# Layernorm of x regrouped to four batches a pass in the attention phase, with its loads, statistics buffers and semaphore counts

A Trainium2 kernel in raw Bass, reviewed for correctness before it was run.

## The reference

~~~python
import numpy as np
import jax
import jax.numpy as jnp
def _softmax(x, axis=-1):
    return jax.nn.softmax(x, axis=axis)
def _gelu(x):
    return jax.nn.gelu(x, approximate=True)
def _silu(x):
    return jax.nn.silu(x)
def _sigmoid(x):
    return jax.nn.sigmoid(x)
def _layernorm(x, axis=-1, eps=1e-05):
    m = jnp.mean(x, axis=axis, keepdims=True)
    v = jnp.var(x, axis=axis, keepdims=True)
    return (x - m) / jnp.sqrt(v + eps)
def _scatter_add(tgt, idx, src, axis=0):
    return tgt.at[idx].add(src)
def _segment_sum(src, seg, n):
    return jax.ops.segment_sum(src, seg, n)
kernel_name = 'mk_flamingo_gated_d1_seqx_r4_f06d11'
def setup_inputs(seed: int=0):
    np.random.seed(seed)
    _w = jnp.asarray
    def _rec_inputs():
        import jax
        import jax.numpy as jnp
        _rk = jax.random.key(seed)
        x = -0.0003929 + 0.9999 * jax.random.normal(jax.random.fold_in(_rk, 1), (128, 128, 256), jnp.float32)
        _lenS = 128 - jax.random.randint(jax.random.fold_in(_rk, 7), (128,), 0, max(1, 128 // 4) + 1, jnp.int32)
        _lenS2 = 128 - jax.random.randint(jax.random.fold_in(_rk, 8), (128,), 0, max(1, 128 // 4) + 1, jnp.int32)
        _ctx_768P = jax.random.normal(jax.random.fold_in(_rk, 11), (128, 16, 192), jnp.float32)
        _ctx_768c = jax.random.dirichlet(jax.random.fold_in(_rk, 511), 0.3 * jnp.ones((16,), jnp.float32), (128, 128))
        _ctx_768t = jnp.einsum('bsk,bkd->bsd', _ctx_768c, _ctx_768P)
        _ctx_768t = _ctx_768t * jax.lax.rsqrt(jnp.mean(jnp.square(_ctx_768t)) + 1e-12) * 0.953939
        ctx_768 = 0.00095986 + 0.999812 * (_ctx_768t + 0.3 * jax.random.normal(jax.random.fold_in(_rk, 611), (128, 128, 192), jnp.float32))
        _validS = jnp.arange(128)[None, :] < _lenS[:, None]
        _validS2 = jnp.arange(128)[None, :] < _lenS2[:, None]
        _causal = jnp.tril(jnp.ones((128, 128), dtype=bool))
        mask_BxS2_bf1 = jnp.ones((128, 128), dtype=bool)
        _g = jax.random.normal(jax.random.fold_in(_rk, 9001), (2, 1), jnp.float32)
        _g = jnp.sign(_g) * jnp.maximum(jnp.abs(_g), 1.0) + (_g == 0) * 1.0
        g_xattn = _g[0]
        g_ffn = _g[1]
        return (x, ctx_768, mask_BxS2_bf1, g_xattn, g_ffn)
    x, ctx_768, mask_BxS2_bf1, g_xattn, g_ffn = _rec_inputs()
    def _L0_xattn_setup():
        import jax, jax.numpy as jnp
        import numpy as np
        DIM = 256
        CTX_DIM = 192
        HEADS = 16
        key = jax.random.key(seed)
        ks = jax.random.split(key, 7)
        B, N, M = (4, 1024, 64)
        x = jax.random.normal(ks[0], (B, N, DIM), dtype=jnp.float32)
        context = jax.random.normal(ks[1], (B, M, CTX_DIM), dtype=jnp.float32)
        context_mask = jnp.ones((B, M), dtype=bool)
        s_d = 1.0 / np.sqrt(DIM)
        s_c = 1.0 / np.sqrt(CTX_DIM)
        Wq = jax.random.normal(ks[2], (DIM, DIM), dtype=jnp.float32) * s_d
        Wk = jax.random.normal(ks[3], (CTX_DIM, DIM), dtype=jnp.float32) * s_c
        Wv = jax.random.normal(ks[4], (CTX_DIM, DIM), dtype=jnp.float32) * s_c
        Wo = jax.random.normal(ks[5], (DIM, DIM), dtype=jnp.float32) * s_d
        return {'x': x, 'context': context, 'context_mask': context_mask, 'Wq': Wq, 'Wk': Wk, 'Wv': Wv, 'Wo': Wo}
    _L0_xattn_all = _L0_xattn_setup()
    _L0_xattn_in = {k: v for k, v in _L0_xattn_all.items() if k in ('Wq', 'Wk', 'Wv', 'Wo')}
    del _L0_xattn_all
    def _L0_ffn_setup():
        import jax, jax.numpy as jnp
        import numpy as np
        EMB = 256
        FF = 4 * EMB
        def _ternary(w):
            scale = jnp.maximum(jnp.mean(jnp.abs(w)), 1e-08)
            w_t = jnp.clip(jnp.round(w / scale), -1.0, 1.0)
            return w + jax.lax.stop_gradient(w_t - w)
        key = jax.random.key(seed)
        kx, k1, k2, kb1, kb2 = jax.random.split(key, 5)
        x = jax.random.normal(kx, (4, 512, EMB), dtype=jnp.float32)
        lim1 = 1.0 / np.sqrt(EMB)
        lim2 = 1.0 / np.sqrt(FF)
        W1 = jax.random.uniform(k1, (FF, EMB), jnp.float32, -lim1, lim1)
        b1 = jax.random.uniform(kb1, (FF,), jnp.float32, -lim1, lim1)
        W2 = jax.random.uniform(k2, (EMB, FF), jnp.float32, -lim2, lim2)
        b2 = jax.random.uniform(kb2, (EMB,), jnp.float32, -lim2, lim2)
        return {'x': x, 'W1': W1, 'b1': b1, 'W2': W2, 'b2': b2}
    _L0_ffn_all = _L0_ffn_setup()
    _L0_ffn_in = {k: v for k, v in _L0_ffn_all.items() if k in ('W1', 'b1', 'W2', 'b2')}
    del _L0_ffn_all
    return {'x': x, 'ctx_768': ctx_768, 'mask_BxS2_bf1': mask_BxS2_bf1, 'g_xattn': g_xattn, 'g_ffn': g_ffn, 'L0_xattn_Wq': _L0_xattn_in['Wq'], 'L0_xattn_Wk': _L0_xattn_in['Wk'], 'L0_xattn_Wv': _L0_xattn_in['Wv'], 'L0_xattn_Wo': _L0_xattn_in['Wo'], 'L0_ffn_W1': _L0_ffn_in['W1'], 'L0_ffn_b1': _L0_ffn_in['b1'], 'L0_ffn_W2': _L0_ffn_in['W2'], 'L0_ffn_b2': _L0_ffn_in['b2']}
def reference(x, ctx_768, mask_BxS2_bf1, g_xattn, g_ffn, L0_xattn_Wq, L0_xattn_Wk, L0_xattn_Wv, L0_xattn_Wo, L0_ffn_W1, L0_ffn_b1, L0_ffn_W2, L0_ffn_b2):
    import jax
    import jax.numpy as jnp
    def _L0_xattn_ref(x, context, context_mask, Wq, Wk, Wv, Wo):
        import jax, jax.numpy as jnp
        import numpy as np
        DIM = 256
        CTX_DIM = 192
        HEADS = 16
        B, N, _ = x.shape
        M = context.shape[1]
        hd = DIM // HEADS
        scale = hd ** (-0.5)
        q = (x @ Wq).reshape(B, N, HEADS, hd).transpose(0, 2, 1, 3)
        k = (context @ Wk).reshape(B, M, HEADS, hd).transpose(0, 2, 1, 3)
        v = (context @ Wv).reshape(B, M, HEADS, hd).transpose(0, 2, 1, 3)
        scores = jnp.einsum('bhid,bhjd->bhij', q, k) * scale
        max_neg = -jnp.finfo(scores.dtype).max
        scores = jnp.where(context_mask[:, None, None, :], scores, max_neg)
        attn = jax.nn.softmax(scores, axis=-1)
        out = jnp.einsum('bhij,bhjd->bhid', attn, v)
        out = out.transpose(0, 2, 1, 3).reshape(B, N, DIM)
        return out @ Wo
    def _L0_ffn_ref(x, W1, b1, W2, b2):
        import jax, jax.numpy as jnp
        import numpy as np
        EMB = 256
        FF = 4 * EMB
        def _ternary(w):
            scale = jnp.maximum(jnp.mean(jnp.abs(w)), 1e-08)
            w_t = jnp.clip(jnp.round(w / scale), -1.0, 1.0)
            return w + jax.lax.stop_gradient(w_t - w)
        h = jnp.einsum('bsd,fd->bsf', x, _ternary(W1)) + b1
        h = jax.nn.gelu(h, approximate=False)
        out = jnp.einsum('bsf,df->bsd', h, _ternary(W2)) + b2
        return out
    x = x + jnp.tanh(g_xattn[0]) * _L0_xattn_ref(_layernorm(x, axis=-1), ctx_768, mask_BxS2_bf1, L0_xattn_Wq, L0_xattn_Wk, L0_xattn_Wv, L0_xattn_Wo)
    x = x + jnp.tanh(g_ffn[0]) * _L0_ffn_ref(_layernorm(x, axis=-1), L0_ffn_W1, L0_ffn_b1, L0_ffn_W2, L0_ffn_b2)
    return x
_drawn_inputs = setup_inputs
def setup_inputs(seed=0):
    import zlib
    import numpy as np
    out = dict(_drawn_inputs(seed))
    spreads = {}
    factors = {'L0_ffn_b1': 22.894, 'L0_ffn_b2': 64.0}
    for name, (base, spread) in spreads.items():
        noise = np.random.default_rng([zlib.crc32(name.encode()), seed]).standard_normal(out[name].shape)
        drawn = base * np.exp(spread * noise) if base else spread * noise
        out[name] = jnp.asarray(drawn.astype(out[name].dtype))
    for name, factor in factors.items():
        out[name] = (out[name] * factor).astype(out[name].dtype)
    return out
~~~

## The kernel before

This version passed the check below.

Parts that the change does not touch are left out, as marked.

~~~python
from contextlib import ExitStack
import concourse.bass as bass
from concourse import mybir
F32 = mybir.dt.float32
F16 = mybir.dt.float16
BF16 = mybir.dt.bfloat16
I32 = mybir.dt.int32
U8 = mybir.dt.uint8
ACT = mybir.ActivationFunctionType
ALU = mybir.AluOpType
AX = mybir.AxisListType
HEADS = 16
EPS = 1e-5
NEWTON = 3
RSQRT_SEED = float(0x5F3759DF)
LN_PARTS = 5 + 3 * NEWTON
LN_AHEAD = 8
class Group:
    def __init__(self, half, parity):
        self.half, self.parity = half, parity
    def after(self, k):
        s = self.parity + k
        return Group(self.half + s // 2, s % 2)
    @property
    def n(self):
        return self.half * 2 + self.parity
    def batch(self, b):
        return self.half * 4 + (2 * self.parity + b)
def bass_gated_cross_attention_ternary_ffn(
    nc: bass.Bass, x, ctx_in, mask, g_xattn, g_ffn, wq, wk, wv, wo, w1, b1, w2, b2, out
):
    B, S, D = x.shape
    C = ctx_in.shape[2]
    FF = w1.shape[0]
    P = 128
    HD = D // HEADS
    KD = D // P
    C1 = C - P
    T = 2 * S
    NG = B // 2
    UH = 4
    UNITS = HEADS // UH
    VC = 2 * HD + 1
    FB = FF // P
    QB = 4
    NQ = B // QB
    SCALE = float(HD) ** -0.5
    HR = 3 * HD
    SR = HR + 2
    RB = 64
    RK = 34
    MOVES = 4
    MAX_UNIT = 64.0
    LAG = 2
    HBUF = 4
    assert S == P and D == KD * P and 0 < C1 <= P and UH * S == 512 and B % 8 == 0 and FB % HBUF == 0
    x_v = x.rearrange("b s d -> s b d")
    out_v = out.rearrange("b s d -> s b d")
    ctx_v = ctx_in.rearrange("b s c -> s b c")
    with ExitStack() as top:
        def sem(name):
            return top.enter_context(nc.semaphore(name))
        def sb(name, shape, dt, where=top):
            return where.enter_context(nc.sbuf_tensor(name, shape, dt))
        xres = sb("xres", [P, B, D], F32)
        ident = sb("ident", [P, P], F32)
        ident16 = sb("ident16", [P, P], F16)
        ones = sb("ones", [P, P], F32)
        gates = sb("gates", [P, 4], F32)
        stats = sb("stats", [P, QB, 6], F32)
        meanvar = sb("meanvar", [P, QB, 2], F32)
        rstd = sb("rstd", [P, 4, QB], F32)
        wstat = sb("wstat", [P, 8], F32)
        gate_x, gate_f = gates[:, 2:3], gates[:, 3:4]
        one = ExitStack()
        q_rows, k_rows = [None] * 2, [None] * 2
        for p in range(2):
            q_rows[p] = sb(f"q_rows{p}", [P, 2, HEADS, S], F16, one)
            k_rows[p] = sb(f"k_rows{p}", [P, 2, HEADS, S], F16, one)
        wq_sb = sb("wq_sb", [P, KD, D], F32, one)
        wk_sb = sb("wk_sb", [P, 2, D], F32, one)
# ... lines 82 to 86 left out
        ctx_sb = [sb(f"ctx_sb{p}", [P, 2, C], F32, one) for p in range(2)]
        xln = sb("xln", [P, 2, D], F32, one)
        xlnT = sb("xlnT", [P, KD, T], F32, one)
        ctxT = [sb(f"ctxT{p}", [P, 2, T], F32, one) for p in range(2)]
        q16 = [sb(f"q16_{p}", [P, 2, 2, KD, S], F16, one) for p in range(2)]
        k16 = sb("k16", [P, 2, 2, KD, S], F16, one)
        v16 = [sb(f"v16_{p}", [P, 2, HEADS, VC], F16, one) for p in range(2)]
        prob = [sb(f"prob{p}", [P, UH * S], F32, one) for p in range(UNITS)]
        probl = [sb(f"probl{p}", [P, UH * S], F16, one) for p in range(UNITS)]
        wq_raw = prob[0][:].rearrange("p (k n) -> p k n", k=KD)
        wk_raw = prob[1][:].rearrange("p (k n) -> p k n", k=2)
# ... lines 98 to 115 left out
        b2g = sb("b2g", [P, D], F32, two)
        yln = sb("yln", [P, QB, D], F32, two)
        y16 = [sb(f"y16_{p}", [P, 2, KD, QB * S], F16, two) for p in range(2)]
        hid = [sb(f"hid{p}", [P, QB * S], F32, two) for p in range(HBUF)]
        hidl = [sb(f"hidl{p}", [P, QB * S], F16, two) for p in range(HBUF)]
        ystage = [sb(f"ystage{p}", [P, QB, D], F32, two) for p in range(2)]
        two.close()
        bank = [top.enter_context(nc.psum_tensor(f"bank{i}", [P, 512], F32)) for i in range(8)]
# ... lines 124 to 130 left out
        mask_in = sem("mask_in")
        mask_f32 = sem("mask_f32")
        mask_transposed = sem("mask_transposed")
        mask_copied = sem("mask_copied")
        mask_counted = sem("mask_counted")
        mask_set = sem("mask_set")
        masks_picked, v_masked = sem("masks_picked"), sem("v_masked")
        gates_in = sem("gates_in")
        gates_set = sem("gates_set")
        x_in = [sem(f"x_in{p}") for p in range(2)]
        ctx_loaded = [sem(f"ctx_loaded{p}") for p in range(2)]
        ln_step = sem("ln_step")
        ln_ready, ln_done = sem("ln_ready"), sem("ln_done")
        x_transposed, xT_copied = sem("x_transposed"), sem("xT_copied")
        ctx_transposed, ctxT_copied = sem("ctx_transposed"), sem("ctxT_copied")
        q_made, q_high, q_split = sem("q_made"), sem("q_high"), sem("q_split")
        k_made, k_high, k_split = sem("k_made"), sem("k_high"), sem("k_split")
        v_made, v_high, v_split = sem("v_made"), sem("v_high"), sem("v_split")
        q_moved = [sem(f"q_moved{b}") for b in range(2)]
# ... lines 150 to 162 left out
        b2_scaled = sem("b2_scaled")
        y_step, y_ready, y_done = sem("y_step"), sem("y_ready"), sem("y_done")
        y_transposed, y_high, y_split = sem("y_transposed"), sem("y_high"), sem("y_split")
        biased = sem("biased")
# ... lines 167 to 169 left out
        NC_SETS = 3
        def move_parts(sp, g, b, parts, src, dst, moved):
            for r, part in zip((0, HD, 2 * HD, RB), parts):
                sp.dma_start(dst[g.parity][r:r + HD, b], src[:, part, b]).then_inc(moved[b], 16)
        def move_heads(sp, g, b, split, free):
            if free is not None:
                sp.wait_ge(scored, free)
            sp.wait_ge(q_split, split)
            move_parts(sp, g, b, (0, 1, 0, 0), q16[g.parity], q_rows, q_moved)
            sp.wait_ge(k_split, split)
            move_parts(sp, g, b, (0, 0, 1, 0), k16, k_rows, k_moved)
        def move_max(sp, g, b, copied):
            sp.wait_ge(maxT_copied, copied)
            sp.dma_start(q_rows[g.parity][HR:SR, b], smaxT[b][:]).then_inc(max_moved[b], 16)
        def load_x(sp, g):
            sp.dma_start(xres[:, bass.ds(g.batch(0), 2), :], x_v[:, bass.ds(g.batch(0), 2), :]).then_inc(
                x_in[g.parity], 16)
        def load_ctx(sp, g):
            sp.dma_start(ctx_sb[g.parity][:], ctx_v[:, bass.ds(g.batch(0), 2), :]).then_inc(
                ctx_loaded[g.parity], 16)
        def sp_group(sp, g, left):
            first = isinstance(g.half, int) and g.n == 0
            def held(value):
                return value if isinstance(value, int) else sp.snap(value)
            split1, split2 = held(g.n + 2), held(g.n + 3)
            scored_before = None if first else held(2 * UNITS * g.n)
            scored_b0 = held(2 * UNITS * g.n + UNITS)
            max_b1, max_b0 = held(g.batch(1) + 1), held(g.batch(0) + 3)
            x_past = held(2 * (g.n + 3))
            if left >= 4:
                sp.wait_ge(ln_done, x_past)
                load_x(sp, g.after(4))
            if left >= 3:
                sp.wait_ge(ctx_transposed, split1)
                load_ctx(sp, g.after(3))
            if left >= 1:
                move_heads(sp, g.after(1), 1, split1, scored_before)
            move_max(sp, g, 1, max_b1)
            if left >= 2:
                move_heads(sp, g.after(2), 0, split2, scored_b0)
            if left >= 1:
                move_max(sp, g.after(1), 0, max_b0)
        def transpose_x(pe, g, tr_free):
            for busy in tr_free:
                pe.wait_ge(*busy)
            pe.wait_ge(ln_done, 2 * (g.n + 1))
            for k in range(KD):
                for b in range(2):
                    last = pe.transpose(tr_bank[:, k * T + b * S:k * T + (b + 1) * S],
                                        xln[:, b, k * P:(k + 1) * P], ident[:])
            last.then_inc(x_transposed, 1)
            return [(xT_copied, g.n + 1)]
# ... lines 222 to 269 left out
        def transpose_max(pe, g, b, tr_free):
# ... lines 271 to 276 left out
            return [(maxT_copied, n + 1)]
        def scores(pe, g, b, u, rough=None):
            n = g.batch(b) * UNITS + u
            if rough is not None:
# ... lines 281 to 294 left out
        def weigh(pe, g, b, u):
            n = g.batch(b)
            half, c0 = u // 2, u % 2 * UH
            pe.wait_ge(prob_split, n * UNITS + (u + 1))
            if b == 0 and u == 0:
                pe.wait_ge(v_masked, g.n + 1)
# ... lines 301 to 328 left out
        def pe_first(pe):
# ... lines 330 to 334 left out
            g0, g1 = Group(0, 0), Group(0, 1)
            pe.wait_ge(ln_done, 2)
            tr = transpose_x(pe, g0, [])
            pe.wait_ge(weights_in, 16 * 6)
# ... lines 339 to 364 left out
        def pe_group(pe, g, left):
# ... lines 366 to 393 left out
            if not first:
                tr = project_out(pe, g.batch(0) - 1, tr)
            scores(pe, g, 1, 1, (g1, 0, 3) if left >= 1 else None)
            weigh(pe, g, 0, 3)
            if left >= 3:
                tr = transpose_x(pe, g.after(3), tr)
            scores(pe, g, 1, 2, (g1, 1, 0) if left >= 1 else None)
            weigh(pe, g, 1, 0)
            if left >= 1:
                tr = transpose_max(pe, g1, 0, tr)
                if left >= 2:
                    pe.wait_ge(k_split, g.n + 3)
                else:
                    pe.wait_ge(v_split, g.n + 1)
                project_v(pe, g1, 0)
            scores(pe, g, 1, 3, (g1, 1, 1) if left >= 1 else None)
            weigh(pe, g, 1, 1)
            tr = transpose_attn(pe, g.batch(0), 0, tr)
            if left >= 1:
                project_v(pe, g1, 1)
            if left == 0:
                tr = project_out(pe, g.batch(0), tr)
                for u in range(2, UNITS):
                    weigh(pe, g, 1, u)
                tr = transpose_attn(pe, g.batch(1), 1, tr)
                project_out(pe, g.batch(1), tr)
        def apply_x(act, g):
            act.wait_ge(ln_ready, g.n + 1)
            if not (isinstance(g.half, int) and g.n == 0):
                act.wait_ge(x_transposed, g.n)
            for b in range(2):
                act.activation(xln[:, b, :], row_of(g.batch(b)), ACT.Identity, bias=rstd[:, 3, b:b + 1],
                               scale=rstd[:, 1, b:b + 1]).then_inc(ln_done, 1)
        def copy_xT(act, g):
            act.wait_ge(x_transposed, g.n + 1)
            if not (isinstance(g.half, int) and g.n == 0):
                act.wait_ge(q_made, g.n)
            act.copy(xlnT[:].rearrange("p k t -> p (k t)"), tr_bank[:]).then_inc(xT_copied, 1)
        def copy_ctxT(act, g):
            act.wait_ge(ctx_transposed, g.n + 1)
            if not (isinstance(g.half, int) and g.n < 2):
                act.wait_ge(v_made, g.n - 1)
# ... lines 436 to 451 left out
        def high_v(act, g):
            act.wait_ge(v_made, g.n + 1)
            if not (isinstance(g.half, int) and g.n < 2):
                act.wait_ge(weighed, 2 * UNITS * (g.n - 1))
            act.wait_ge(masks_picked, g.n + 1)
            for b in range(2):
# ... lines 458 to 468 left out
        def exponentials(act, g, b, u):
            n = g.batch(b) * UNITS + u
            act.wait_ge(scored, n + 1)
            if not (isinstance(n, int) and n < UNITS):
                act.wait_ge(weighed, n - (UNITS - 1))
            act.activation(prob[u][:], st_bank[u % 2][:], ACT.Exp, bias=0.0,
                           scale=masks[g.parity][:, 2 + b:3 + b]).then_inc(exp_done, 1)
        def copy_attnT(act, n):
            act.wait_ge(attn_transposed, n + 1)
# ... lines 478 to 498 left out
        def act_group(act, g, left):
# ... lines 500 to 503 left out
            if left >= 2:
                copy_ctxT(act, g2)
                high_q(act, g2)
            copy_maxT(act, g, 1)
            exponentials(act, g, 0, 2)
# ... lines 509 to 511 left out
            if left >= 3:
                apply_x(act, g3)
            if left >= 2:
                high_k(act, g2)
            exponentials(act, g, 1, 0)
            exponentials(act, g, 1, 1)
            if left >= 3:
                copy_xT(act, g3)
            exponentials(act, g, 1, 2)
            if left >= 1:
                copy_maxT(act, g1, 0)
            exponentials(act, g, 1, 3)
            copy_attnT(act, g.batch(0))
            if left >= 1:
                high_v(act, g1)
            if left == 0:
                copy_attnT(act, g.batch(1))
        def ln_part(dve, i, rows, step, base, ready):
            n = len(rows)
            half, y, t, shift = (rstd[:, k, 0:n] for k in range(4))
            if i > 0:
                dve.wait_ge(step, base + i)
            if i == 0:
                for b, row in enumerate(rows):
                    last = dve.bn_stats(stats[:, b, :], row)
            elif i == 1:
                dve.tensor_copy(t, stats[:, 0:n, 1])
                for b in range(n):
                    last = dve.bn_aggr(meanvar[:, b, :], stats[:, b, :])
            elif i == 2:
                last = dve.tensor_scalar(t, meanvar[:, 0:n, 1], EPS, None, ALU.add)
            elif i == 3:
                dve.tensor_scalar(y.bitcast(I32), t.bitcast(I32), -0.5, RSQRT_SEED, ALU.mult, ALU.add)
                last = dve.tensor_scalar(half, t, -0.5, None, ALU.mult)
            elif i == LN_PARTS - 1:
                dve.scalar_tensor_tensor(shift, meanvar[:, 0:n, 0], -1.0, y, ALU.mult,
                                         ALU.mult).then_inc(ready, 1)
                return
            elif i % 3 == 1:
                last = dve.tensor_tensor(t, y, y, ALU.mult)
            elif i % 3 == 2:
                last = dve.tensor_tensor(t, t, half, ALU.mult)
            else:
                last = dve.scalar_tensor_tensor(y, t, 1.5, y, ALU.add, ALU.mult)
            last.then_inc(step, 1)
        def row_of(batch):
            return xres[:, bass.ds(batch, 1), :].rearrange("p o d -> p (o d)")
        def norm_x(dve, g, parts):
            for i in parts:
                if i == 0:
                    dve.wait_ge(x_in[g.parity], 16 * (g.half + 1))
                if i == 3 and not (isinstance(g.half, int) and g.n == 0):
                    dve.wait_ge(ln_done, 2 * g.n)
                rows = [row_of(g.batch(b)) for b in range(2)] if i == 0 else (None,) * 2
                ln_part(dve, i, rows, ln_step, g.n * (LN_PARTS - 1), ln_ready)
        def low_q(dve, g):
            dve.wait_ge(q_high, g.n + 1)
            for b in range(2):
                last = dve.tensor_tensor(q16[g.parity][:, 1, b], by_batch(pj_bank)[:, b], q16[g.parity][:, 0, b],
                                         ALU.subtract)
            last.then_inc(q_split, 1)
        def low_k(dve, g):
            dve.wait_ge(k_high, g.n + 1)
            for b in range(2):
                last = dve.tensor_tensor(k16[:, 1, b], by_batch(pj_bank)[:, b], k16[:, 0, b], ALU.subtract)
            last.then_inc(k_split, 1)
        def pick_masks(pool, g):
            if not (isinstance(g.half, int) and g.n < 2):
                pool.wait_ge(weighed, 2 * UNITS * (g.n - 1))
            for c, source in ((0, vmask), (2, escale)):
                last = pool.tensor_tensor(masks[g.parity][:, c:c + 2], source[:, bass.ds(g.batch(0), 2)],
                                          ones[:, 0:2], ALU.mult)
            last.then_inc(masks_picked, 1)
            pool.wait_ge(masks_picked, g.n + 1)
            for b in range(2):
                last = pool.tensor_tensor(v16[g.parity][:, b, :, 2 * HD], ones[:, 0:HEADS],
                                          masks[g.parity][:, b:b + 1].to_broadcast([P, HEADS]), ALU.mult)
            last.then_inc(v_masked, 1)
        def low_v(dve, g):
# ... lines 591 to 603 left out
        def round_max(dve, g, b):
            n = g.batch(b)
            dve.wait_ge(max_taken, (n + 1) * UNITS)
            dve.tensor_scalar(smax16[:, b, 0:HEADS], smax[:, b, :], 1.0 / MAX_UNIT, None,
                              ALU.mult).then_inc(max_rounded, 1)
        def low_max(dve, g, b):
            n = g.batch(b)
            dve.wait_ge(max_rounded, n + 1)
            dve.scalar_tensor_tensor(smax16[:, b, HEADS:2 * HEADS], smax[:, b, :], 1.0 / MAX_UNIT,
                                     smax16[:, b, 0:HEADS], ALU.mult, ALU.subtract).then_inc(max_split, 1)
        HB = HEADS // 2
        def read_weighed(dve, n, b, half):
            heads = slice(half * HB, (half + 1) * HB)
            dve.wait_ge(weighed, n * UNITS + 2 * (half + 1))
            if not (isinstance(n, int) and n < 2):
                dve.wait_ge(attn_transposed, n - 1)
            pv = pv_bank[half][:, 0:HB * VC].rearrange("p (h c) -> p h c", h=HB)
            dve.reciprocal(rsum[:, b, heads], pv[:, :, 2 * HD])
            dve.tensor_reduce(attn[b][:, heads, :],
                              pv[:, :, 0:2 * HD].rearrange("p h (two d) -> p h d two", two=2), AX.X,
                              ALU.add).then_inc(norm_read, 1)
        def normalise(dve, n, b, half):
            heads = slice(half * HB, (half + 1) * HB)
            dve.wait_ge(norm_read, n * 2 + (half + 1))
            dve.tensor_tensor(attn[b][:, heads, :], attn[b][:, heads, :],
                              rsum[:, b, heads].unsqueeze(2).to_broadcast([P, HB, HD]),
                              ALU.mult).then_inc(norm_done, 1)
        def add_attention(dve, n):
            dve.wait_ge(projected, n + 1)
            row = xres[:, bass.ds(n, 1), :].rearrange("p o d -> p (o d)")
            dve.scalar_tensor_tensor(row, tr_bank[:, 0:D], gate_x, row, ALU.mult, ALU.add).then_inc(x1_done, 1)
        def dve_first(dve):
            dve.memset(ones[:], 1.0).then_inc(consts_set, 1)
            dve.wait_ge(mask_in, 16)
            dve.tensor_copy(maskT, escale[:].bitcast(U8)[:, 0:B]).then_inc(mask_f32, 1)
            g0, g1 = Group(0, 0), Group(0, 1)
            norm_x(dve, g0, range(LN_PARTS))
            dve.wait_ge(mask_transposed, 1)
            dve.tensor_copy(vmask[:], st_bank[0][:, 0:B]).then_inc(mask_copied, 1)
            dve.wait_ge(weights_in, 16 * 6)
            for raw, w in ((wq_raw, wq_sb), (wk_raw, wk_sb)):
                for k in range(2):
                    rows = C1 if raw is wk_raw and k == 1 else P
                    for m in range(KD):
                        last = dve.tensor_copy(
                            w[0:rows, k, m * P:(m + 1) * P].rearrange("p (d j) -> p d j", d=HD),
                            raw[0:rows, k, :].rearrange("p (j m d) -> p m d j", m=KD, d=HD)[:, m])
                    last.then_inc(weights_permuted, 1)
            dve.wait_ge(mask_counted, 1)
            dve.tensor_scalar(maskT, st_bank[1][:, 0:B], 0.5, None, ALU.is_lt)
            dve.tensor_scalar(escale[:], st_bank[1][:, 0:B], 0.5, SCALE, ALU.is_gt, ALU.mult).then_inc(mask_f32, 1)
            dve.wait_ge(mask_f32, 2)
            dve.tensor_tensor(vmask[:], vmask[:], maskT, ALU.max).then_inc(mask_set, 1)
            dve.wait_ge(mask_set, 1)
            norm_x(dve, g1, range(LN_PARTS))
            low_q(dve, g0)
            dve.wait_ge(gates_set, 1)
            low_k(dve, g0)
            norm_x(dve, g0.after(2), range(0, LN_AHEAD))
            low_v(dve, g0)
            norm_x(dve, g0.after(2), range(LN_AHEAD, LN_PARTS))
            low_q(dve, g1)
            for u in range(UNITS):
                take_max(dve, g0, 0, u)
            round_max(dve, g0, 0)
            low_max(dve, g0, 0)
            low_k(dve, g1)
            for u in range(2):
                take_max(dve, g0, 1, u)
            norm_x(dve, g0.after(3), range(0, LN_AHEAD))
        def dve_group(dve, g, left):
            first = isinstance(g.half, int) and g.n == 0
            g1, g2, g3, g4 = (g.after(k) for k in range(1, 5))
            def norm(i):
                if left == 0:
                    norm_y(dve, Group(0, 0), ((i - LN_AHEAD) % LN_PARTS,))
                if i < LN_AHEAD and left >= 4:
                    norm_x(dve, g4, (i,))
                if i >= LN_AHEAD and left >= 3:
                    norm_x(dve, g3, (i,))
            take_max(dve, g, 1, 2)
            norm(8)
            if not first:
                add_attention(dve, g.batch(0) - 2)
            norm(9)
            take_max(dve, g, 1, 3)
            round_max(dve, g, 1)
            norm(10)
            low_max(dve, g, 1)
            if not first:
                read_weighed(dve, g.batch(0) - 1, 1, 1)
                normalise(dve, g.batch(0) - 1, 1, 1)
            norm(11)
            if left >= 2:
                low_q(dve, g2)
            norm(12)
            if left >= 1:
                take_max(dve, g1, 0, 0)
            norm(13)
            if left >= 1:
                take_max(dve, g1, 0, 1)
            read_weighed(dve, g.batch(0), 0, 0)
            normalise(dve, g.batch(0), 0, 0)
            if left >= 1:
                take_max(dve, g1, 0, 2)
            if left >= 2:
                low_k(dve, g2)
            if not first:
                add_attention(dve, g.batch(0) - 1)
            if left >= 1:
                take_max(dve, g1, 0, 3)
                round_max(dve, g1, 0)
                low_max(dve, g1, 0)
            norm(0)
            read_weighed(dve, g.batch(0), 0, 1)
            norm(1)
            normalise(dve, g.batch(0), 0, 1)
            norm(2)
            if left >= 1:
                take_max(dve, g1, 1, 0)
            norm(3)
            if left >= 1:
                take_max(dve, g1, 1, 1)
            norm(4)
            read_weighed(dve, g.batch(1), 1, 0)
            norm(5)
            normalise(dve, g.batch(1), 1, 0)
            norm(6)
            if left >= 1:
                low_v(dve, g1)
            norm(7)
            if left == 0:
                sum_weights(dve, 0)
                add_attention(dve, g.batch(0))
                read_weighed(dve, g.batch(1), 1, 1)
                normalise(dve, g.batch(1), 1, 1)
                sum_weights(dve, 1)
                add_attention(dve, g.batch(1))
        def low_prob(pool, g, b, u):
            n = g.batch(b) * UNITS + u
            pool.wait_ge(exp_done, n + 1)
            pool.tensor_tensor(probl[u][:], prob[u][:], prob[u][:].bitcast(BF16)[:, 1::2],
                               ALU.subtract).then_inc(prob_split, 1)
        def pool_group(pool, g, left):
            for b in range(2):
                for u in range(UNITS):
                    low_prob(pool, g, b, u)
                    if b == 1 and u == 0 and left >= 1:
                        pick_masks(pool, g.after(1))
        def over_pairs(engine, do, pairs, apart=1):
            for s in range(2):
                do(engine, Group(0, s), 2 * pairs - 1 - s)
            with engine.Fori(1, pairs - apart) as i:
                for s in range(2):
                    do(engine, Group(i, s), 2 * apart + 1 - s)
            for r in range(pairs - apart, pairs):
                for s in range(2):
                    do(engine, Group(r, s), 2 * (pairs - r) - 1 - s)
        def over_groups(engine, do, apart=1):
            over_pairs(engine, do, NG // 2, apart)
        def steps(engine, do):
            over_pairs(engine, do, NQ // 2)
        def sum_weights(dve, i):
            dve.wait_ge(ffn_in, 16 * 2)
            dve.tensor_reduce(wstat[:, i:i + 1], (w1_raw, w2_raw)[i][:].rearrange("p a b -> p (a b)"), AX.X,
                              ALU.add, apply_absolute_value=True).then_inc(w_step, 1)
        def thresholds(dve):
            dve.wait_ge(w_summed, 1)
            dve.tensor_scalar(wstat[:, 2:4], h_bank[0][:, 0:2], 0.5 / float(FF * D), 0.5e-8, ALU.mult,
                              ALU.max).then_inc(w_step, 1)
            dve.wait_ge(w_step, 3)
            dve.tensor_scalar(wstat[:, 4:6], wstat[:, 2:4], -1.0, None, ALU.mult).then_inc(w_step, 1)
            dve.wait_ge(w_step, 4)
        def make_ternary(dve, i):
            raw, tern = ((w1_raw, w1_t), (w2_raw, w2_t))[i]
            flat = raw[:].rearrange("p a b -> p (a b)")
            if i:
                dve.wait_ge(w_ternary, i)
            dve.tensor_scalar(w_neg[:], flat, wstat[:, 4 + i:5 + i], None, ALU.is_lt).then_inc(w_step, 1)
            dve.wait_ge(w_step, 5 + i)
            dve.scalar_tensor_tensor(tern[:].rearrange("p a b -> p (a b)"), flat, wstat[:, 2 + i:3 + i],
                                     w_neg[:], ALU.is_gt, ALU.subtract).then_inc(w_ternary, 1)
        def scale_b2(dve):
            dve.wait_ge(ffn_b2_in, 16)
            dve.tensor_scalar(b2g[:], b2_sb[:], gate_f, None, ALU.mult).then_inc(b2_scaled, 1)
        def prepare_weights_pe(pe):
            pe.wait_ge(w_step, 2)
# ... lines 791 to 793 left out
            for i, (tern, rows, cols) in enumerate(((w1_t, FB, KD), (w2_t, KD, FB))):
                pe.wait_ge(w_ternary, i + 1)
                for c in range(cols):
                    for r in range(rows):
                        q, o = n // 8, n % 8
                        if o == 0 and q >= 2:
# ... lines 800 to 805 left out
                if i == 0:
                    pe.wait_ge(wT_copied, 2)
                    for f in range(LAG):
                        hidden(pe, Group(0, 0), f)
        def prepare_weights_act(act):
            flat = [w1T[:, k, :] for k in range(KD)] + [
                w2T[:, 4 * q:4 * q + 4, :].rearrange("p f d -> p (f d)") for q in range(FB // 4)]
            for q, dst in enumerate(flat):
                act.wait_ge(w_transposed, q + 1)
                act.copy(dst, y_bank[0][q % 2][:].bitcast(F16)).then_inc(wT_copied, 1)
                if q == 1:
                    act.wait_ge(b1_in, 16)
                    for f in range(LAG):
                        gelu(act, Group(0, 0), f)
        def norm_y(dve, g, parts):
            for i in parts:
                if i == 3 and not (isinstance(g.half, int) and g.n == 0):
                    dve.wait_ge(y_done, QB * g.n)
                rows = [row_of(g.n * QB + b) for b in range(QB)] if i == 0 else (None,) * QB
                ln_part(dve, i, rows, y_step, g.n * (LN_PARTS - 1), y_ready)
        def apply_y(act, g, batches):
            act.wait_ge(y_ready, g.n + 1)
            if not (isinstance(g.half, int) and g.n == 0):
                act.wait_ge(y_transposed, KD * g.n)
            for b in batches:
                act.activation(yln[:, b, :], row_of(g.n * QB + b), ACT.Identity, bias=rstd[:, 3, b:b + 1],
                               scale=rstd[:, 1, b:b + 1]).then_inc(y_done, 1)
        def transpose_y(pe, g):
            pe.wait_ge(y_done, QB * (g.n + 1))
            for k in range(KD):
                if not (isinstance(g.half, int) and g.n == 0):
                    pe.wait_ge(y_split, KD * g.n)
                for b in range(QB):
                    last = pe.transpose(yt_bank[k][:, b * S:(b + 1) * S], yln[:, b, k * P:(k + 1) * P], ident[:])
                last.then_inc(y_transposed, 1)
        def high_y(act, g):
# ... lines 842 to 864 left out
        def gelu(act, g, f):
            n = g.n * FB + f
            act.wait_ge(h_made, n + 1)
            if not (isinstance(n, int) and n < HBUF):
                act.wait_ge(h_used, n - (HBUF - 1))
            act.activation(hid[f % HBUF][:], h_bank[f % 2][:], ACT.Gelu, bias=b1_sb[:, f:f + 1]).then_inc(gelu_done, 1)
        def low_h(dve, g, f):
            n = g.n * FB + f
# ... lines 873 to 875 left out
        def second(pe, g, f):
            n = g.n * FB + f
            if f == 0 and not (isinstance(g.half, int) and g.n < 2):
                pe.wait_ge(y_added, QB * (g.n - 1))
            pe.wait_ge(h_split, n + 1)
            for b in range(QB):
# ... lines 882 to 912 left out
        def add_y(dve, g, batches):
# ... lines 914 to 917 left out
            for b in batches:
                o = y_bank[g.parity][b // 2][:, (b % 2) * D:(b % 2 + 1) * D]
                dve.scalar_tensor_tensor(ystage[g.parity][:, b, :], o, gate_f,
                                         xres[:, bass.ds(g.n * QB + b, 1), :].rearrange("p o d -> p (o d)"),
                                         ALU.mult, ALU.add).then_inc(y_added, 1)
        def dve_step(dve, g, left):
            first = isinstance(g.half, int) and g.n == 0
            for f in range(FB):
                low_h(dve, g, f)
                if f < 4 and left >= 1:
                    norm_y(dve, g.after(1), (range(0, 2), range(2, 6), range(6, 10), range(10, LN_PARTS))[f])
                if f in (4, 5) and not first:
                    add_y(dve, g.after(-1), range((f - 4) * QB // 2, (f - 3) * QB // 2))
                if f == FB - 2 and left >= 1:
                    low_y(dve, g.after(1))
            if left == 0:
                add_y(dve, g, range(QB))
        def pool_step(pool, g, left):
            pool.wait_ge(y_done, QB * (g.n + 1))
            rows = xres[:, bass.ds(g.n * QB, QB), :]
            pool.tensor_tensor(rows, rows, b2g[:].unsqueeze(1).to_broadcast([P, QB, D]), ALU.add).then_inc(biased, 1)
        def sp_step(sp, g, left):
            sp.wait_ge(y_added, QB * (g.n + 1))
            sp.dma_start(out_v[:, bass.ds(g.n * QB, QB), :], ystage[g.parity][:]).then_inc(y_out[g.parity], 16)
        block = top.enter_context(nc.Block())
        @block.sync
        def _(sp):
            sp.dma_start(escale[:].bitcast(U8)[:, 0:S], mask).then_inc(mask_in, 16)
            load_x(sp, Group(0, 0))
            load_ctx(sp, Group(0, 0))
            load_x(sp, Group(0, 1))
            sp.dma_start(wq_raw, wq.rearrange("(k p) n -> p k n", p=P)).then_inc(weights_in, 16)
            sp.dma_start(wk_raw[:, 0, :], wk[0:P, :]).then_inc(weights_in, 16)
            sp.dma_start(wk_raw[0:C1, 1, :], wk[P:C, :]).then_inc(weights_in, 16)
            sp.dma_start(wv_sb[:, 0, :], wv[0:P, :]).then_inc(weights_in, 16)
            sp.dma_start(wv_sb[0:C1, 1, :], wv[P:C, :]).then_inc(weights_in, 16)
            sp.dma_start(wo_sb[:], wo.rearrange("(k p) n -> p k n", p=P)).then_inc(weights_in, 16)
            load_ctx(sp, Group(0, 1))
            sp.dma_start(gates[:, 0:1], g_xattn.partition_broadcast(P)).then_inc(gates_in, 16)
            sp.dma_start(gates[:, 1:2], g_ffn.partition_broadcast(P)).then_inc(gates_in, 16)
            sp.wait_ge(ln_done, 2)
            load_x(sp, Group(1, 0))
            sp.wait_ge(ctx_transposed, 1)
            load_ctx(sp, Group(1, 0))
            sp.wait_ge(k_rows_set, 3)
            for b in range(2):
                move_heads(sp, Group(0, 0), b, 1, None)
            sp.wait_ge(ln_done, 4)
            load_x(sp, Group(1, 1))
            sp.wait_ge(rough_scored, 1)
            move_max(sp, Group(0, 0), 0, 1)
            sp.wait_ge(k_rows_set, 6)
            move_heads(sp, Group(0, 1), 0, 2, None)
            over_groups(sp, sp_group, 2)
            sp.wait_ge(scored, 2 * UNITS * (NG - 1))
            sp.dma_start(w1_raw[:], w1.rearrange("(f p) d -> p f d", p=P)).then_inc(ffn_in, 16)
            sp.dma_start(w2_raw[:], w2.rearrange("(k p) f -> p k f", p=P)).then_inc(ffn_in, 16)
            sp.wait_ge(x1_done, B)
            with nc.allow_non_contiguous_dma(reason="1024 biases, one a row"):
                sp.dma_start(b1_sb[:], b1.rearrange("(f p) -> p f", p=P)).then_inc(b1_in, 16)
            sp.dma_start(b2_sb[:], b2.partition_broadcast(P)).then_inc(ffn_b2_in, 16)
            steps(sp, sp_step)
            for p in range(2):
# ... lines 981 to 1026 left out
_INS = ["x", "ctx_768", "mask_BxS2_bf1", "g_xattn", "g_ffn", "L0_xattn_Wq", "L0_xattn_Wk", "L0_xattn_Wv",
        "L0_xattn_Wo", "L0_ffn_W1", "L0_ffn_b1", "L0_ffn_W2", "L0_ffn_b2"]
_OUTS = [((128, 128, 256), "float32")]
def kernel(**inputs):
# ... lines 1031 to 1036 left out
    for name in _INS:
        a = _np.ascontiguousarray(inputs[name])
        arrays[f"in_{name}_dram"] = a
        args.append(nc.dram_tensor(f"in_{name}_dram", a.shape, _mybir.dt.from_np(a.dtype), kind="ExternalInput").ap())
    for i, (shape, dtype) in enumerate(_OUTS):
        dt = _mybir.dt.from_np(_np.dtype(dtype))
        args.append(nc.dram_tensor(f"out_{i}_dram", shape, dt, kind="ExternalOutput").ap())
# ... lines 1044 to 1048 left out
~~~

## The change

The attention phase normalised x two batches at a time. It now runs one statistics and Newton chain per four batches (two groups), so the Vector engine issues about half as many small instructions. Scale and shift move to a separate `norm` tensor, so the chain for the next half can run in `rstd` while the Scalar engine still reads the last result; only the last Newton step waits. x is loaded four batches per DMA on a single `x_in` semaphore, and the FFN layernorm uses the same buffers.

~~~diff
--- before.py
+++ after.py
@@ -13,9 +13,8 @@
 EPS = 1e-5
 NEWTON = 3
 RSQRT_SEED = float(0x5F3759DF)
 LN_PARTS = 5 + 3 * NEWTON
-LN_AHEAD = 8
 class Group:
     def __init__(self, half, parity):
         self.half, self.parity = half, parity
     def after(self, k):
@@ -68,9 +67,10 @@
         ones = sb("ones", [P, P], F32)
         gates = sb("gates", [P, 4], F32)
         stats = sb("stats", [P, QB, 6], F32)
         meanvar = sb("meanvar", [P, QB, 2], F32)
-        rstd = sb("rstd", [P, 4, QB], F32)
+        rstd = sb("rstd", [P, 3, QB], F32)
+        norm = sb("norm", [P, 2, QB], F32)
         wstat = sb("wstat", [P, 8], F32)
         gate_x, gate_f = gates[:, 2:3], gates[:, 3:4]
         one = ExitStack()
         q_rows, k_rows = [None] * 2, [None] * 2
@@ -136,9 +136,9 @@
         mask_set = sem("mask_set")
         masks_picked, v_masked = sem("masks_picked"), sem("v_masked")
         gates_in = sem("gates_in")
         gates_set = sem("gates_set")
-        x_in = [sem(f"x_in{p}") for p in range(2)]
+        x_in = sem("x_in")
         ctx_loaded = [sem(f"ctx_loaded{p}") for p in range(2)]
         ln_step = sem("ln_step")
         ln_ready, ln_done = sem("ln_ready"), sem("ln_done")
         x_transposed, xT_copied = sem("x_transposed"), sem("xT_copied")
@@ -180,11 +180,10 @@
             move_parts(sp, g, b, (0, 0, 1, 0), k16, k_rows, k_moved)
         def move_max(sp, g, b, copied):
             sp.wait_ge(maxT_copied, copied)
             sp.dma_start(q_rows[g.parity][HR:SR, b], smaxT[b][:]).then_inc(max_moved[b], 16)
-        def load_x(sp, g):
-            sp.dma_start(xres[:, bass.ds(g.batch(0), 2), :], x_v[:, bass.ds(g.batch(0), 2), :]).then_inc(
-                x_in[g.parity], 16)
+        def load_x(sp, half):
+            sp.dma_start(xres[:, bass.ds(half * QB, QB), :], x_v[:, bass.ds(half * QB, QB), :]).then_inc(x_in, 16)
         def load_ctx(sp, g):
             sp.dma_start(ctx_sb[g.parity][:], ctx_v[:, bass.ds(g.batch(0), 2), :]).then_inc(
                 ctx_loaded[g.parity], 16)
         def sp_group(sp, g, left):
@@ -192,14 +191,14 @@
             def held(value):
                 return value if isinstance(value, int) else sp.snap(value)
             split1, split2 = held(g.n + 2), held(g.n + 3)
             scored_before = None if first else held(2 * UNITS * g.n)
-            scored_b0 = held(2 * UNITS * g.n + UNITS)
+            scored_b0 = held((g.n + 3) * (2 * UNITS) - 5 * UNITS)
             max_b1, max_b0 = held(g.batch(1) + 1), held(g.batch(0) + 3)
-            x_past = held(2 * (g.n + 3))
-            if left >= 4:
-                sp.wait_ge(ln_done, x_past)
-                load_x(sp, g.after(4))
+            x_past = held(g.half + 3) if g.parity == 1 else None
+            if g.parity == 1 and left >= 6:
+                sp.wait_ge(ln_ready, x_past)
+                load_x(sp, g.half + 3)
             if left >= 3:
                 sp.wait_ge(ctx_transposed, split1)
                 load_ctx(sp, g.after(3))
             if left >= 1:
@@ -417,14 +416,15 @@
                     weigh(pe, g, 1, u)
                 tr = transpose_attn(pe, g.batch(1), 1, tr)
                 project_out(pe, g.batch(1), tr)
         def apply_x(act, g):
-            act.wait_ge(ln_ready, g.n + 1)
+            act.wait_ge(ln_ready, g.half + 1)
             if not (isinstance(g.half, int) and g.n == 0):
                 act.wait_ge(x_transposed, g.n)
             for b in range(2):
-                act.activation(xln[:, b, :], row_of(g.batch(b)), ACT.Identity, bias=rstd[:, 3, b:b + 1],
-                               scale=rstd[:, 1, b:b + 1]).then_inc(ln_done, 1)
+                r = 2 * g.parity + b
+                act.activation(xln[:, b, :], row_of(g.batch(b)), ACT.Identity, bias=norm[:, 1, r:r + 1],
+                               scale=norm[:, 0, r:r + 1]).then_inc(ln_done, 1)
         def copy_xT(act, g):
             act.wait_ge(x_transposed, g.n + 1)
             if not (isinstance(g.half, int) and g.n == 0):
                 act.wait_ge(q_made, g.n)
@@ -526,45 +526,45 @@
                 high_v(act, g1)
             if left == 0:
                 copy_attnT(act, g.batch(1))
         def ln_part(dve, i, rows, step, base, ready):
-            n = len(rows)
-            half, y, t, shift = (rstd[:, k, 0:n] for k in range(4))
+            half, y, t = (rstd[:, k, :] for k in range(3))
             if i > 0:
                 dve.wait_ge(step, base + i)
             if i == 0:
                 for b, row in enumerate(rows):
                     last = dve.bn_stats(stats[:, b, :], row)
             elif i == 1:
-                dve.tensor_copy(t, stats[:, 0:n, 1])
-                for b in range(n):
+                dve.tensor_copy(t, stats[:, :, 1])
+                for b in range(QB):
                     last = dve.bn_aggr(meanvar[:, b, :], stats[:, b, :])
             elif i == 2:
-                last = dve.tensor_scalar(t, meanvar[:, 0:n, 1], EPS, None, ALU.add)
+                dve.tensor_scalar(half, meanvar[:, :, 1], EPS, -0.5, ALU.add, ALU.mult)
+                last = dve.tensor_scalar(t, meanvar[:, :, 1], EPS, None, ALU.add)
             elif i == 3:
-                dve.tensor_scalar(y.bitcast(I32), t.bitcast(I32), -0.5, RSQRT_SEED, ALU.mult, ALU.add)
-                last = dve.tensor_scalar(half, t, -0.5, None, ALU.mult)
+                last = dve.tensor_scalar(y.bitcast(I32), t.bitcast(I32), -0.5, RSQRT_SEED, ALU.mult, ALU.add)
             elif i == LN_PARTS - 1:
-                dve.scalar_tensor_tensor(shift, meanvar[:, 0:n, 0], -1.0, y, ALU.mult,
+                dve.scalar_tensor_tensor(norm[:, 1, :], meanvar[:, :, 0], -1.0, norm[:, 0, :], ALU.mult,
                                          ALU.mult).then_inc(ready, 1)
                 return
             elif i % 3 == 1:
                 last = dve.tensor_tensor(t, y, y, ALU.mult)
             elif i % 3 == 2:
                 last = dve.tensor_tensor(t, t, half, ALU.mult)
             else:
-                last = dve.scalar_tensor_tensor(y, t, 1.5, y, ALU.add, ALU.mult)
+                last = dve.scalar_tensor_tensor(norm[:, 0, :] if i == LN_PARTS - 2 else y, t, 1.5, y, ALU.add,
+                                                ALU.mult)
             last.then_inc(step, 1)
         def row_of(batch):
             return xres[:, bass.ds(batch, 1), :].rearrange("p o d -> p (o d)")
-        def norm_x(dve, g, parts):
+        def norm_x(dve, half, parts):
             for i in parts:
                 if i == 0:
-                    dve.wait_ge(x_in[g.parity], 16 * (g.half + 1))
-                if i == 3 and not (isinstance(g.half, int) and g.n == 0):
-                    dve.wait_ge(ln_done, 2 * g.n)
-                rows = [row_of(g.batch(b)) for b in range(2)] if i == 0 else (None,) * 2
-                ln_part(dve, i, rows, ln_step, g.n * (LN_PARTS - 1), ln_ready)
+                    dve.wait_ge(x_in, 16 * (half + 1))
+                if i == LN_PARTS - 2 and not (isinstance(half, int) and half == 0):
+                    dve.wait_ge(ln_done, QB * half)
+                rows = [row_of(half * QB + b) for b in range(QB)] if i == 0 else ()
+                ln_part(dve, i, rows, ln_step, half * (LN_PARTS - 1), ln_ready)
         def low_q(dve, g):
             dve.wait_ge(q_high, g.n + 1)
             for b in range(2):
                 last = dve.tensor_tensor(q16[g.parity][:, 1, b], by_batch(pj_bank)[:, b], q16[g.parity][:, 0, b],
@@ -636,9 +636,9 @@
             dve.memset(ones[:], 1.0).then_inc(consts_set, 1)
             dve.wait_ge(mask_in, 16)
             dve.tensor_copy(maskT, escale[:].bitcast(U8)[:, 0:B]).then_inc(mask_f32, 1)
             g0, g1 = Group(0, 0), Group(0, 1)
-            norm_x(dve, g0, range(LN_PARTS))
+            norm_x(dve, 0, range(LN_PARTS))
             dve.wait_ge(mask_transposed, 1)
             dve.tensor_copy(vmask[:], st_bank[0][:, 0:B]).then_inc(mask_copied, 1)
             dve.wait_ge(weights_in, 16 * 6)
             for raw, w in ((wq_raw, wq_sb), (wk_raw, wk_sb)):
@@ -654,85 +654,81 @@
             dve.tensor_scalar(escale[:], st_bank[1][:, 0:B], 0.5, SCALE, ALU.is_gt, ALU.mult).then_inc(mask_f32, 1)
             dve.wait_ge(mask_f32, 2)
             dve.tensor_tensor(vmask[:], vmask[:], maskT, ALU.max).then_inc(mask_set, 1)
             dve.wait_ge(mask_set, 1)
-            norm_x(dve, g1, range(LN_PARTS))
             low_q(dve, g0)
             dve.wait_ge(gates_set, 1)
             low_k(dve, g0)
-            norm_x(dve, g0.after(2), range(0, LN_AHEAD))
+            norm_x(dve, 1, range(0, LN_PARTS - 2))
             low_v(dve, g0)
-            norm_x(dve, g0.after(2), range(LN_AHEAD, LN_PARTS))
+            norm_x(dve, 1, range(LN_PARTS - 2, LN_PARTS))
             low_q(dve, g1)
             for u in range(UNITS):
                 take_max(dve, g0, 0, u)
             round_max(dve, g0, 0)
             low_max(dve, g0, 0)
             low_k(dve, g1)
             for u in range(2):
                 take_max(dve, g0, 1, u)
-            norm_x(dve, g0.after(3), range(0, LN_AHEAD))
         def dve_group(dve, g, left):
             first = isinstance(g.half, int) and g.n == 0
-            g1, g2, g3, g4 = (g.after(k) for k in range(1, 5))
+            g1, g2 = g.after(1), g.after(2)
             def norm(i):
                 if left == 0:
-                    norm_y(dve, Group(0, 0), ((i - LN_AHEAD) % LN_PARTS,))
-                if i < LN_AHEAD and left >= 4:
-                    norm_x(dve, g4, (i,))
-                if i >= LN_AHEAD and left >= 3:
-                    norm_x(dve, g3, (i,))
+                    norm_y(dve, Group(0, 0), (i,))
+                if g.parity == 0 and left >= 4:
+                    norm_x(dve, g.half + 2, (i,))
+            norm(0)
             take_max(dve, g, 1, 2)
-            norm(8)
             if not first:
                 add_attention(dve, g.batch(0) - 2)
-            norm(9)
+            norm(1)
             take_max(dve, g, 1, 3)
             round_max(dve, g, 1)
-            norm(10)
+            norm(2)
             low_max(dve, g, 1)
+            norm(3)
             if not first:
                 read_weighed(dve, g.batch(0) - 1, 1, 1)
                 normalise(dve, g.batch(0) - 1, 1, 1)
-            norm(11)
             if left >= 2:
                 low_q(dve, g2)
-            norm(12)
+            norm(4)
             if left >= 1:
                 take_max(dve, g1, 0, 0)
-            norm(13)
+            norm(5)
             if left >= 1:
                 take_max(dve, g1, 0, 1)
+            norm(6)
             read_weighed(dve, g.batch(0), 0, 0)
+            norm(7)
             normalise(dve, g.batch(0), 0, 0)
             if left >= 1:
                 take_max(dve, g1, 0, 2)
             if left >= 2:
                 low_k(dve, g2)
+            norm(8)
             if not first:
                 add_attention(dve, g.batch(0) - 1)
+            norm(9)
             if left >= 1:
                 take_max(dve, g1, 0, 3)
                 round_max(dve, g1, 0)
                 low_max(dve, g1, 0)
-            norm(0)
+            norm(10)
             read_weighed(dve, g.batch(0), 0, 1)
-            norm(1)
+            norm(11)
             normalise(dve, g.batch(0), 0, 1)
-            norm(2)
             if left >= 1:
                 take_max(dve, g1, 1, 0)
-            norm(3)
+            norm(12)
             if left >= 1:
                 take_max(dve, g1, 1, 1)
-            norm(4)
+            norm(13)
             read_weighed(dve, g.batch(1), 1, 0)
-            norm(5)
             normalise(dve, g.batch(1), 1, 0)
-            norm(6)
             if left >= 1:
                 low_v(dve, g1)
-            norm(7)
             if left == 0:
                 sum_weights(dve, 0)
                 add_attention(dve, g.batch(0))
                 read_weighed(dve, g.batch(1), 1, 1)
@@ -818,19 +814,22 @@
                     for f in range(LAG):
                         gelu(act, Group(0, 0), f)
         def norm_y(dve, g, parts):
             for i in parts:
-                if i == 3 and not (isinstance(g.half, int) and g.n == 0):
-                    dve.wait_ge(y_done, QB * g.n)
-                rows = [row_of(g.n * QB + b) for b in range(QB)] if i == 0 else (None,) * QB
+                if i == LN_PARTS - 2:
+                    if isinstance(g.half, int) and g.n == 0:
+                        dve.wait_ge(ln_done, B)
+                    else:
+                        dve.wait_ge(y_done, QB * g.n)
+                rows = [row_of(g.n * QB + b) for b in range(QB)] if i == 0 else ()
                 ln_part(dve, i, rows, y_step, g.n * (LN_PARTS - 1), y_ready)
         def apply_y(act, g, batches):
             act.wait_ge(y_ready, g.n + 1)
             if not (isinstance(g.half, int) and g.n == 0):
                 act.wait_ge(y_transposed, KD * g.n)
             for b in batches:
-                act.activation(yln[:, b, :], row_of(g.n * QB + b), ACT.Identity, bias=rstd[:, 3, b:b + 1],
-                               scale=rstd[:, 1, b:b + 1]).then_inc(y_done, 1)
+                act.activation(yln[:, b, :], row_of(g.n * QB + b), ACT.Identity, bias=norm[:, 1, b:b + 1],
+                               scale=norm[:, 0, b:b + 1]).then_inc(y_done, 1)
         def transpose_y(pe, g):
             pe.wait_ge(y_done, QB * (g.n + 1))
             for k in range(KD):
                 if not (isinstance(g.half, int) and g.n == 0):
@@ -942,11 +941,10 @@
         block = top.enter_context(nc.Block())
         @block.sync
         def _(sp):
             sp.dma_start(escale[:].bitcast(U8)[:, 0:S], mask).then_inc(mask_in, 16)
-            load_x(sp, Group(0, 0))
+            load_x(sp, 0)
             load_ctx(sp, Group(0, 0))
-            load_x(sp, Group(0, 1))
             sp.dma_start(wq_raw, wq.rearrange("(k p) n -> p k n", p=P)).then_inc(weights_in, 16)
             sp.dma_start(wk_raw[:, 0, :], wk[0:P, :]).then_inc(weights_in, 16)
             sp.dma_start(wk_raw[0:C1, 1, :], wk[P:C, :]).then_inc(weights_in, 16)
             sp.dma_start(wv_sb[:, 0, :], wv[0:P, :]).then_inc(weights_in, 16)
@@ -954,22 +952,22 @@
             sp.dma_start(wo_sb[:], wo.rearrange("(k p) n -> p k n", p=P)).then_inc(weights_in, 16)
             load_ctx(sp, Group(0, 1))
             sp.dma_start(gates[:, 0:1], g_xattn.partition_broadcast(P)).then_inc(gates_in, 16)
             sp.dma_start(gates[:, 1:2], g_ffn.partition_broadcast(P)).then_inc(gates_in, 16)
-            sp.wait_ge(ln_done, 2)
-            load_x(sp, Group(1, 0))
+            sp.wait_ge(ln_ready, 1)
+            load_x(sp, 1)
             sp.wait_ge(ctx_transposed, 1)
             load_ctx(sp, Group(1, 0))
             sp.wait_ge(k_rows_set, 3)
             for b in range(2):
                 move_heads(sp, Group(0, 0), b, 1, None)
-            sp.wait_ge(ln_done, 4)
-            load_x(sp, Group(1, 1))
+            sp.wait_ge(ln_ready, 2)
+            load_x(sp, 2)
             sp.wait_ge(rough_scored, 1)
             move_max(sp, Group(0, 0), 0, 1)
             sp.wait_ge(k_rows_set, 6)
             move_heads(sp, Group(0, 1), 0, 2, None)
-            over_groups(sp, sp_group, 2)
+            over_groups(sp, sp_group, 3)
             sp.wait_ge(scored, 2 * UNITS * (NG - 1))
             sp.dma_start(w1_raw[:], w1.rearrange("(f p) d -> p f d", p=P)).then_inc(ffn_in, 16)
             sp.dma_start(w2_raw[:], w2.rearrange("(k p) f -> p k f", p=P)).then_inc(ffn_in, 16)
             sp.wait_ge(x1_done, B)
~~~

## The check

The check is the build for the chip, then a run in the instruction-level simulator with its race detector on. The run must end, and the outputs must be finite and agree with the reference within bounds. The ways it can end:

A. it passes
B. a data race: two accesses to the same memory (SBUF, PSUM or DRAM) that nothing orders, a PSUM bank conflict among them
C. a semaphore race: a wait that different increments can meet, or an increment or clear that is not ordered with a wait and can change what the wait sees
D. deadlock or hang: instructions wait on each other for ever, whether the build finds the cycle, the simulator stops, or the run times out
E. NaN or inf turns up in an output or on the way
F. wrong values: finite, but they differ from the reference by more than the check allows
G. a read of memory that was never written or still holds another tile's data, or an access out of bounds
H. the build refuses the kernel: no space, an operand or instruction that the hardware rules do not allow, or a check of the builder such as low-precision accumulation
I. the chip stops the program with an error

## The review, before the run

**x loads.** `load_x(0)`, `(1)` and `(2)` are in the preamble. `sp_group` adds `load_x(g.half + 3)` at parity 1 when `left >= 6`. There left = 62 − 2h, so h = 0..28 loads halves 3..31. With `apart` 3 the SP loop covers i = 1..28 and passes left = 6 at s = 1, so the condition holds on every trip. The peeled halves 29..31 have left 4, 2 and 0 at parity 1, and load nothing. That makes 32 loads.

**`x_in`, now one semaphore.** Load k+1 is issued only after `ln_ready >= k+1`. That increment ends `norm_x(k)`, which began with `wait_ge(x_in, 16 * (half + 1))`. At most one load is in flight, so a later DMA's partial increments cannot satisfy an earlier wait. Safe.

**Who normalises.** `dve_first` does halves 0 and 1. `dve_group(h,0)` does h+2 when `left >= 4`. The old code needed `left >= 4` at both parities, so the unseen Vector loop must peel at least two pairs. Half 31 is then done at h = 29.

**`norm`.** DVE writes scale at part 12 and shift at part 13; ACT reads both in `apply_x`. The write waits `ln_done >= QB * half`. For half h+2 that is 4h+8, the count after `apply_x` of n = 2h+3, the last reader of half h+1. ACT reads half h after `ln_ready >= h + 1`, and `r = 2 * g.parity + b` picks the right column. The first `norm_y` waits `ln_done >= B`: 64 groups × 2 = 128. Later ones wait `y_done >= QB * g.n`.

**`rstd`, `stats`, `meanvar`.** Only DVE touches them. Parts 0..12 give 13 step increments, and base is `half * (LN_PARTS - 1)`. `half` is now written in part 2 just before `t`, which carries the increment; the old part 3 used the same pattern for `y`. Part 12 is 12 % 3 == 0, so it is the Newton update that writes `norm[:, 0, :]`. Part 13 reads it after a step wait.

**Deadlock.** The doubtful place is SP at (h,1), which waits `ln_ready >= h+3` before moving heads.
- That needs `dve_group(h,0)` through `norm(13)`, including `take_max(g1,1,1)`. Its rough scores need the heads of (g1,1) and the maxima of (g,1), both moved in `sp_group(h,0)`.
- `norm(12)` needs `apply_x(g3)`, which ACT issues before `high_k(g2)`; DVE already consumed `high_k(g2)` in `low_k(g2)`.
- In the other direction, `norm(0)` of (h,0) needs the load at the head of `sp_group(h-1,1)`. SP's earlier waits use only DVE work up to (h-1,0).
- In the preamble, SP now waits `ln_ready >= 2`, which lies behind `low_v(g0)`. The next SP item, `move_max(Group(0,0),0)`, already needed `take_max`, later in DVE order.
- For g = (h,1), `apply_x(g3)` needs `norm_x(h+2)`, finished one group earlier.

**Lost ordering edges.** ACT's `apply_x(g1)` no longer waits behind the last mask steps, up to `mask_set`. Its later work is gated by `q_made`, `masks_picked` and `scored`. `y_ready` rises slightly earlier, but the last `act_group` ends on `copy_attnT(g.batch(1))`, which follows the last `normalise`. The old `y_ready` also preceded the last `project_out`, so it could not have protected the memory shared with phase two.

**SP arithmetic.** `(g.n + 3) * (2 * UNITS) - 5 * UNITS` = 8n + 4, as before.

**Names.** `def norm(i)` is local to `dve_group`; `ln_part` and `apply_x` still see the tensor.

**Numerics.** `(var + eps) * -0.5` equals the old `t * -0.5`.

**Space.** `rstd` shrinks from 64 to 48 bytes a partition and `norm` adds 32. `xres` takes 128 KiB and the phase-one tensors roughly 78 KiB, against the roughly 208 KiB usable that the Trainium skill's SBUF page gives. The fit is tight, but only 16 bytes are added before padding.

Least trust: the SP wait on `ln_ready` ahead of the head moves, then the SBUF margin, since some allocations are not shown.

A 0.89, B 0.03, C 0.015, D 0.03, E 0.003, F 0.012, G 0.005, H 0.014, I 0.001

Forecast: A

## The result

The version passed the check. It also gave the right result on a Trainium2 chip.

## Which parts matter

Each of these was run through the same check:

- the change without its part at lines 711 to 832 (from `if not first:`) of the kernel before: was refused by the build ("IndexError: index 3 for dimension 1 is out of range [0, 3) for [128, 3, 4]. Note bass does not support negative indexing. /   line 1041, in kernel: bass_gated_cross_attention_ternary_ffn(nc, *args) /   line 1004, in bass_gated_cross_attention_ternary_ffn: @block.scalar")

## Why

The version passed the check and gave the right result on a chip. The orderings below are read from the code. The slips named with them are not run.

**One load in flight on `x_in`.** Two semaphores became one, and a DMA raises its semaphore in parts. `sp.wait_ge(ln_ready, x_past)` with `x_past = held(g.half + 3)` lets load h+3 go out only after `norm_x(h+2)` has finished. That pass began with `dve.wait_ge(x_in, 16 * (half + 1))`, so load h+2 had landed in full. The rows of `xres` are distinct, so this wait guards the count and not the bytes. Without any order between the loads, increments of two loads could meet one wait.

**Thirty-two loads.** The preamble issues halves 0 to 2. `sp_group` at parity 1 issues `load_x(sp, g.half + 3)` when `left >= 6`. `over_groups(sp, sp_group, 3)` gives pair 0, a loop over pairs 1 to 28 in which `left` is 6 at s = 1, and peeled pairs 29 to 31 with 4, 2 and 0. Pairs 0 to 28 therefore load halves 3 to 31. With the old `apart` of 2 the loop would pass 4 and load nothing. `x_in` would then stop at 64, while `norm_x(4)` waits for 80.

**`norm` between the Vector and Scalar engines.** The Vector engine writes the scale in part 12 and the shift in part 13. Before part 12 it waits `ln_done` at `QB * half`. Each group adds 2, so 4 × half means that every group of the earlier halves has been applied. In the other direction `apply_x` waits `ln_ready` at `g.half + 1` and selects its column by `r = 2 * g.parity + b`. Had the old factor been kept, as `2 * half`, this wait would have covered only half of the earlier reads, and from half 2 on none of those of the half just before. The first `norm_y` waits `ln_done` at `B`, which is 64 groups × 2 = 128.

**The chain.** `rstd` is now private to the Vector engine. Parts 0 to 12 give 13 increments, which matches the base `half * (LN_PARTS - 1)`. Part 12 is a Newton update (12 % 3 is 0), so the third update is the one that lands in `norm[:, 0, :]`.

**No cycle at the load.** In `dve_group(h,0)` the holder of `ln_ready = h+3` is `norm(13)`, which stands after `take_max(dve, g1, 1, 1)`. The heads and maxima needed up to there are moved by the end of `sp_group(h,0)`. The waiter is the first wait of `sp_group(h,1)`, which comes after those moves. One group on, `norm(0)` of pair h+1 waits for the load that follows this wait, and `norm(13)` of pair h stands earlier in Vector order. `norm(12)` needs `apply_x(g3)`. The Scalar engine issues that before `high_k(g2)`, and the Vector engine has consumed `high_k(g2)` in `low_k(g2)` before it reaches `norm(12)`.

**The preamble.** Part 12 of `norm_x(1)` waits `ln_done` at 4 after `low_v(g0)`. The earlier version reached the same count in part 3 of `g0.after(2)`, before `low_v(g0)`, and passed.

**The run with a part left out.** Among other old lines it kept the old `apply_y`, with its bias at `rstd[:, 3, b:b + 1]`, while `rstd` had three rows. The build refused index 3 inside `@block.scalar`. This shows that shrinking `rstd` and moving the FFN readers to `norm` belong together. No simulation was reached, so it tests none of the waits.

**Not settled.** No run removed a single wait, so which of them the race detector would have missed is unknown. The first `norm_y` wait on `ln_done` may repeat an order that the Scalar and Vector engines already had.

## On a chip

The simulator need not show every order in which the parts of a DMA's completion arrive, and the Trainium skill's DMA page reports stale data on trn2 when two loads in flight share a semaphore. On `x_in` this kernel avoids that by code, through the `ln_ready` wait before each `load_x` after the first. The right result on a chip agrees, though it gives no bound on rare timings.

## The review in hindsight

The forecast was right. The deciding step was to place the SP wait on `ln_ready` in program order: the needs of `dve_group(h,0)` up to `norm(13)` are moved by the end of `sp_group(h,0)`, before SP reaches the wait. Counting the `left` values against `apart` 3, giving exactly 32 loads, closed the other likely hang. The `ln_done` count was worked out with real group numbers.

Two steps were weaker. For the preamble the review checked SP but did not say why the Vector engine's own `ln_done` wait at 4 is safe there; the earlier version's part 3 wait, reached before `low_v(g0)`, would have closed it. On the earlier `y_ready` it named the Scalar engine's last `copy_attnT` and argued that the old signal could not have been the guard, without showing what guards all of the memory shared with phase two. The pass covers that point; the review did not prove it.

## What to carry to other kernels

When per-slot DMA semaphores are merged into one and each load is still waited for by its own count rather than by the total of all loads in flight, show that a load is issued only after a wait has seen the whole previous one; the Trainium skill's DMA page explains why such counts from two loads in flight mislead. When work moves to a coarser unit, recount every wait in the new unit, and recheck the peeled and looped trips against the raised threshold. When a shared buffer is split or shrunk, find every reader, those of a later phase included: here one reader left behind was enough for the build to refuse the kernel.
